# A change to a kernel

A Trainium2 kernel in Tile for eight cores. Each change is traced through the code before it is run; then its result is given, and at the end why.

## The inputs

From the reference program:

~~~python
kernel_name = 'mk_xattn_ffn_d2_seqx_r4_cc5652'
~~~

The reference program's inputs, by name, type and shape, before any split over the cores:

~~~text
x: bfloat16 [8, 512, 256]
ctx_1024: bfloat16 [8, 64, 256]
mask_Bx1x1xS2_ff0: bfloat16 [8, 1, 1, 64]
L0_xattn_wq: bfloat16 [256, 256]
L0_xattn_bq: bfloat16 [256]
L0_xattn_wk: bfloat16 [256, 256]
L0_xattn_bk: bfloat16 [256]
L0_xattn_wv: bfloat16 [256, 256]
L0_xattn_bv: bfloat16 [256]
L0_xattn_wo: bfloat16 [256, 256]
L0_xattn_bo: bfloat16 [256]
L0_ffn_w_router: bfloat16 [256]
L0_ffn_w_block: bfloat16 [256, 256]
L1_xattn_Wq: bfloat16 [256, 256]
L1_xattn_bq: bfloat16 [256]
L1_xattn_Wk: bfloat16 [256, 256]
L1_xattn_bk: bfloat16 [256]
L1_xattn_Wv: bfloat16 [256, 256]
L1_xattn_bv: bfloat16 [256]
L1_xattn_Wo: bfloat16 [256, 256]
L1_xattn_bo: bfloat16 [256]
L1_ffn_gate_w: bfloat16 [8, 256]
L1_ffn_gate_up_proj: bfloat16 [8, 2048, 256]
L1_ffn_down_proj: bfloat16 [8, 256, 1024]
~~~

## The kernel

This version passes the check below.

~~~python
import contextlib
import numpy as np
import ml_dtypes
import concourse.bass as bass
from concourse import mybir
from concourse.dve_ops import TENSOR_TENSOR_REDUCE
from concourse.libnrt import CoreAddress, logical_to_physical_core_id
from concourse.replica_groups import get_dma_mask_from_physical
A = mybir.AluOpType
F = mybir.ActivationFunctionType
AX = mybir.AxisListType
f32 = mybir.dt.float32
f16 = mybir.dt.float16
bf16 = mybir.dt.bfloat16
GROUPS = [list(range(8))]
C8 = ("core_a", "core_b", "hbm")
def input_shard_spec():
    return {
        "x": (C8, None, None),
        "ctx_1024": (C8, None, None),
        "mask_Bx1x1xS2_ff0": (C8, None, None, None),
        "L1_ffn_gate_up_proj": (C8, None, None),
        "L1_ffn_down_proj": (C8, None, None),
    }
def _consts():
    p = np.arange(128)[:, None]
    c = np.arange(128)[None, :]
    ident = (p == c).astype(np.float32)
    kmask = 0.25 * (p // 16 == np.arange(8)[None, :])
    m2 = ((p >= 64) == (np.arange(32)[None, :] >= 16)).astype(np.float32)
    ind = np.zeros((128, 8, 128), np.float32)
    for j in range(8):
        ind[:, j, :] = -1.0 * ((p < 96) & (p % 32 == 1 + 2 * j + (c >= 64)))
    ones = np.ones((128, 128), np.float32)
    tri = (p < c).astype(np.float32)
    return np.concatenate([ident, kmask, m2, ind.reshape(128, -1), ones, tri], 1).astype(ml_dtypes.bfloat16)
def kernel(tc, ins, outs):
    nc = tc.nc
    out = outs[0]
    cst = nc.inline_tensor(_consts(), name="cst_tab")
    iot = nc.inline_tensor(np.arange(1, 513, dtype=np.float16)[None, :], name="iota_tab")
    NCST = cst.shape[1]
    with tc.tile_pool(name="wp", bufs=1) as wp, tc.tile_pool(name="sp", bufs=1) as sp, \
            tc.tile_pool(name="tp", bufs=2) as tp, tc.tile_pool(name="dp", bufs=1, space=bass.MemoryType.DRAM) as dp, contextlib.ExitStack() as front:
        ps = front.enter_context(tc.tile_pool(name="ps", bufs=2, space=bass.MemoryType.PSUM))
        order = {}
        def seq(i):
            e = i.ins.engine
            if e in order:
                tc.add_manual_dep(i.ins, order[e].ins.name, mybir.DependencyInfo(mybir.DependencyClass.NoSync, mybir.DependencyReason.DATA))
            order[e] = i
            return i
        class InOrder:
            def __init__(self, eng):
                self.eng = eng
            def __getattr__(self, name):
                f = getattr(self.eng, name)
                return lambda *a, **k: seq(f(*a, **k))
        V, S, T, G = InOrder(nc.vector), InOrder(nc.scalar), InOrder(nc.tensor), InOrder(nc.gpsimd)
        def psS(dt=f32, n=1024):
            return ps.tile([128, n], dt, name="psS", tag="S", bufs=2)
        def psA(dt=f32, n=512):
            return ps.tile([128, n], dt, name="psA", tag="a", bufs=3)
        def psW(dt=f32, n=512):
            return ps.tile([128, n], dt, name="psW", tag="w", bufs=1)
        S.preload_act_table_set("natural_log_exp_and_others")
        wz = sp.tile([128, 512], bf16, name="wz", tag="jk2")
        V.memset(wz[:], 0.0)
        wzp = psW()
        for _ in range(8):
            T.matmul(wzp[:], lhsT=wz[:, 0:128], rhs=wz[:], start=True, stop=True)
        xb = sp.tile([128, 4, 256], bf16, name="xb", tag="xh", bufs=3)
        xsrc = ins["x"].rearrange("b (p j) d -> p (b j) d", p=128)
        nc.sync.dma_start(out=xb[:, 0:2], in_=xsrc[:, 0:2])
        nc.sync.dma_start(out=xb[:, 2:4], in_=xsrc[:, 2:4])
        ck = sp.tile([128, 168], bf16, name="ck")
        nc.scalar.dma_start(out=ck[:], in_=cst[:, 0:168])
        cx = sp.tile([64, 256], bf16, name="cx")
        nc.sync.dma_start(out=cx[:], in_=ins["ctx_1024"].rearrange("b k d -> (b k) d"))
        wraw = [sp.tile([128, 4, 2, 256], bf16, name="wraw0", tag="wr0"), sp.tile([128, 6, 2, 256], bf16, name="wraw1", tag="wr1")]
        wtr = sp.tile([128, 4, 2, 256], bf16, name="wtr", tag="wtr")
        slots = {"L0_xattn_wk": (0, 0), "L0_xattn_wq": (0, 1), "L0_xattn_wv": (0, 2), "L0_xattn_wo": (0, 3), "L0_ffn_w_block": (1, 4),
                 "L1_xattn_Wk": (1, 0), "L1_xattn_Wq": (1, 1), "L1_xattn_Wv": (1, 2), "L1_xattn_Wo": (1, 3)}
        def load_w(name, eng):
            a, b = slots[name]
            t = wraw[a][:, b]
            eng.dma_start(out=t, in_=ins[name].rearrange("(a p) d -> p a d", p=128))
            return t
        def load_col(name, eng):
            t = wp.tile([128, 2], bf16, name="c_" + name)
            eng.dma_start(out=t[:], in_=ins[name].rearrange("(a p) -> p a", p=128))
            return t
        def load_row(name, eng):
            t = wp.tile([128, 256], bf16, name="r_" + name)
            eng.dma_start(out=t[:], in_=ins[name][:].unsqueeze(0).to_broadcast([128, 256]))
            return t
        def load_row1(name, eng):
            t = wp.tile([1, 256], bf16, name="r_" + name)
            eng.dma_start(out=t[:], in_=ins[name][:].unsqueeze(0))
            return t
        wk0 = load_w("L0_xattn_wk", nc.scalar)
        wq0 = load_w("L0_xattn_wq", nc.scalar)
        bk0 = load_col("L0_xattn_bk", nc.sync)
        bq0 = load_col("L0_xattn_bq", nc.sync)
        gur = sp.tile([128, 16, 256], bf16, name="gur", tag="pT", bufs=2)
        gsrc = ins["L1_ffn_gate_up_proj"].rearrange("e (a p) d -> p (e a) d", p=128)
        nc.sync.dma_start(out=gur[:, 0:8], in_=gsrc[:, 0:8])
        nc.sync.dma_start(out=gur[:, 8:16], in_=gsrc[:, 8:16])
        wv0 = load_w("L0_xattn_wv", nc.sync)
        wo0 = load_w("L0_xattn_wo", nc.sync)
        ck2 = sp.tile([128, NCST - 168], bf16, name="ck2")
        nc.sync.dma_start(out=ck2[:], in_=cst[:, 168:NCST])
        mk = sp.tile([128, 64], bf16, name="mk")
        nc.sync.dma_start(out=mk[:], in_=ins["mask_Bx1x1xS2_ff0"].rearrange("b o q k -> (b o q) k").to_broadcast([128, 64]))
        bv0 = load_row1("L0_xattn_bv", nc.sync)
        bo0 = load_row1("L0_xattn_bo", nc.sync)
        wr = load_row("L0_ffn_w_router", nc.sync)
        wk1 = load_w("L1_xattn_Wk", nc.sync)
        bk1 = load_row1("L1_xattn_bk", nc.sync)
        wb = load_w("L0_ffn_w_block", nc.sync)
        wq1 = load_w("L1_xattn_Wq", nc.sync)
        bq1 = load_col("L1_xattn_bq", nc.sync)
        gw = sp.tile([8, 256], bf16, name="gw")
        nc.sync.dma_start(out=gw[:], in_=ins["L1_ffn_gate_w"][:, :])
        wo1 = load_w("L1_xattn_Wo", nc.sync)
        bo1 = load_row("L1_xattn_bo", nc.sync)
        wv1 = load_w("L1_xattn_Wv", nc.sync)
        bv1 = load_row1("L1_xattn_bv", nc.sync)
        x1 = sp.tile([128, 4, 256], f32, name="x1", tag="xf", bufs=5)
        dnr = sp.tile([128, 2, 1024], bf16, name="dnr", tag="xf", bufs=5)
        nc.sync.dma_start(out=dnr[:], in_=ins["L1_ffn_down_proj"].rearrange("e (a p) d -> p (e a) d", p=128))
        iota = sp.tile([128, 512], f16, name="iota")
        nc.sync.dma_start(out=iota[:], in_=iot[:, :].to_broadcast([128, 512]))
        identb = ck[:, 0:128]
        kmask = ck[:, 128:136]
        m2 = ck[:, 136:168]
        ind = ck2[:, 0:1024].rearrange("p (j c) -> p j c", j=8)
        ones = ck2[:, 1024:1152]
        tri = ck2[:, 1152:1280]
        eps = sp.tile([128, 1], f32, name="eps")
        V.memset(eps[:], 1e-5)
        msb = []
        for L in range(2):
            msb.append([])
            for h in range(2):
                t = sp.tile([128, 2, 128], bf16, name="ms%d%d" % (L, h))
                G.memset(t[:], 0.0)
                if L:
                    G.memset(t[:, :, 0:65:32], 1.0)
                msb[-1].append(t)
        ident16 = sp.tile([128, 128], f16, name="ident16")
        ident32 = sp.tile([128, 128], f32, name="ident32")
        m2f = sp.tile([128, 2], f32, name="m2f")
        G.tensor_copy(ident16[:], identb)
        G.tensor_copy(m2f[:], m2[:, 0:32:16])
        def cols_f32(b, name):
            t = sp.tile([128, 2], f32, name=name)
            G.tensor_copy(t[:], b[:])
            return t
        def evac(eng, dst, src):
            if eng is S:
                S.copy(dst, src)
            else:
                eng.tensor_copy(dst, src)
        def transpose_w(w, o, eng, pt):
            for k in range(2):
                for a in range(2):
                    T.transpose(pt[:, k * 256 + a * 128:k * 256 + (a + 1) * 128], w[:, a, k * 128:(k + 1) * 128], identb)
            if eng is not None:
                evac(eng, o.rearrange("p a d -> p (a d)"), pt[:])
        def k_mm(wkT, pk):
            for hh in range(2):
                for k in range(2):
                    T.matmul(pk[:, hh * 64:hh * 64 + 64], lhsT=wkT[:, k, hh * 128:(hh + 1) * 128], rhs=cT[:, k, 0, :], start=(k == 0), stop=(k == 1))
        def spread(kbd, hh, kt, eng):
            eng.tensor_tensor(kbd[:, hh], kt.unsqueeze(1).to_broadcast([128, 8, 64]), kmask.unsqueeze(2).to_broadcast([128, 8, 64]), op=A.mult)
        def prep_v(wvT, bv, pv):
            for k in range(2):
                T.matmul(pv[:, 0:256], lhsT=cT[:, k].rearrange("p r c -> p (r c)"), rhs=wvT[:, k, :], start=(k == 0), stop=False)
            T.matmul(pv[:, 0:256], lhsT=ones[0:1, :], rhs=bv[:], start=False, stop=True)
            return pv
        def place_v(L, pv, eng):
            vbd = wp.tile([128, 8, 34], f16, name="vbd%d" % L)
            G.tensor_copy(vbd[:, :, 32:34], m2[:, 0:32:16].unsqueeze(1).to_broadcast([128, 8, 2]))
            for i in range(2):
                o, src = vbd[:, :, i * 16:(i + 1) * 16], pv[:, 0:256].rearrange("p (j c) -> p j c", j=8)[:, :, i * 16:(i + 1) * 16]
                if eng is S:
                    S.activation(o, src, F.Copy, scale=m2f[:, i:i + 1])
                else:
                    eng.tensor_scalar(o, src, m2f[:, i:i + 1], None, A.mult)
            return vbd
        def stats(x, h, mv, o=0):
            sts = []
            for j in (2 * h - o, 2 * h + 1 - o):
                sts.append(tp.tile([128, 6], f32, name="st", bufs=4))
                V.bn_stats(sts[-1][:], x[:, j, :])
            for i in range(2):
                V.bn_aggr(mv[:, 2 * h + i, :], sts[i][:])
        def psO():
            return psS(f32, 512)[:].rearrange("p (j d) -> p j d", j=2)
        def rstd(mv, rs, a, b):
            S.activation(rs[:, a:b], mv[:, a:b, 1], F.Ln, bias=eps[:])
            S.activation(rs[:, a:b], rs[:, a:b], F.Exp, scale=-0.5)
        def nbias(mv, rs, nb, a, b):
            V.scalar_tensor_tensor(nb[:, a:b], mv[:, a:b, 0], -1.0, rs[:, a:b], A.mult, A.mult)
        def ln_tiles(name):
            return (sp.tile([128, 4, 2], f32, name="mv" + name), sp.tile([128, 4], f32, name="rs" + name),
                    sp.tile([128, 4], f32, name="nb" + name))
        def apply(o, x, rs, nb, j, eng, o_=0):
            src = x[:, j - o_, :]
            if eng is S:
                S.activation(o[:, j, :], src, F.Identity, bias=nb[:, j:j + 1], scale=rs[:, j:j + 1])
            else:
                eng.tensor_scalar(o[:, j, :], src, rs[:, j:j + 1], nb[:, j:j + 1], A.mult, A.add)
        def to_T(xn, o, h, eng):
            pt = psA(f16, 512)
            for k in range(2):
                for i in range(2):
                    T.transpose(pt[:, k * 256 + i * 128:k * 256 + (i + 1) * 128], xn[:, 2 * h + i, k * 128:(k + 1) * 128], ident16[:])
            evac(eng, o[:, :, h * 256:(h + 1) * 256], pt[:].rearrange("p (k c) -> p k c", k=2))
        def q_half(wqT, xT, qT, bqf, h, eng=V):
            pq = (psW() if h else psA(), psA())
            for hh in range(2):
                for k in range(2):
                    T.matmul(pq[hh][:, 0:256], lhsT=wqT[:, k, hh * 128:(hh + 1) * 128], rhs=xT[:, k, h * 256:(h + 1) * 256], start=(k == 0), stop=(k == 1))
            S.activation(qT[:, 0, h * 256:(h + 1) * 256], pq[0][:, 0:256], F.Identity, bias=bqf[:, 0:1])
            if eng is S:
                S.activation(qT[:, 1, h * 256:(h + 1) * 256], pq[1][:, 0:256], F.Identity, bias=bqf[:, 1:2])
            else:
                V.tensor_scalar(qT[:, 1, h * 256:(h + 1) * 256], pq[1][:, 0:256], bqf[:, 1:2], None, A.add)
        def mask_mm(mrow):
            sc = psS()
            for hh in range(2):
                T.matmul(sc[:, hh * 512:(hh + 1) * 512], lhsT=ones, rhs=mrow, start=True, stop=False)
            return sc
        def score_mm(sc, qT, kbd, j, start):
            for hh in range(2):
                T.matmul(sc[:, hh * 512:(hh + 1) * 512], lhsT=qT[:, hh, j * 128:(j + 1) * 128], rhs=kbd[:, hh].rearrange("p h k -> p (h k)"), start=start, stop=True)
        def scores(qT, kbd, mrow, j):
            sc = psS() if mrow is None else mask_mm(mrow)
            score_mm(sc, qT, kbd, j, mrow is None)
            return sc
        def rowmax(o, sc):
            V.tensor_reduce(o, sc[:].rearrange("p (h k) -> p h k", h=16), axis=AX.X, op=A.max)
        def warm(n):
            pt = psW()
            for _ in range(n):
                T.matmul(pt[:], lhsT=ones, rhs=ck2[:, 0:512], start=True, stop=True)
        def max_T(ms, mT, h, eng):
            pm = psA(bf16, 512)
            for i in range(2):
                T.transpose(pm[:, i * 128:(i + 1) * 128], ms[:, i, :], identb)
            evac(eng, mT[:, h * 256:(h + 1) * 256], pm[:, 0:256])
        def exps(kbd, qT, indL, mT, pT, h, hh):
            sT = psS()
            for i in range(4):
                o = sT[:, i * 256:(i + 1) * 256]
                T.matmul(o, lhsT=kbd[:, hh, 2 * i:2 * i + 2, :].rearrange("p h k -> p (h k)"), rhs=qT[:, hh, h * 256:(h + 1) * 256], start=True, stop=False)
                T.matmul(o, lhsT=indL[:, hh * 4 + i, :], rhs=mT[:, h * 256:(h + 1) * 256], start=False, stop=True)
            S.activation(pT[:, hh * 4:hh * 4 + 4, :].rearrange("p a c -> p (a c)"), sT[:], F.Exp)
        def pv_mm(pT, vbd, i):
            pc = psA()
            for jp in range(8):
                T.matmul(pc[:, jp * 34:(jp + 1) * 34], lhsT=pT[:, jp, i * 128:(i + 1) * 128], rhs=vbd[:, jp, :], start=True, stop=True)
            return pc[:, 0:272].rearrange("p (j c) -> p j c", j=8)
        def normalise(pcs, cn, h):
            rds = []
            for i in range(2):
                rds.append(tp.tile([128, 8, 2], f32, name="rdn"))
                V.reciprocal(rds[i][:], pcs[i][:, :, 32:34])
            for i in range(2):
                V.tensor_tensor(cn[:, 2 * h + i, :].rearrange("p (j s c) -> p j s c", j=8, s=2), pcs[i][:, :, 0:32].rearrange("p j (s c) -> p j s c", s=2), rds[i][:].unsqueeze(3).to_broadcast([128, 8, 2, 16]), op=A.mult)
        def o_mm(cT_, woT, po, h):
            for i in range(2):
                for hh in range(2):
                    T.matmul(po[:, i, :], lhsT=cT_[:, hh, (2 * h + i) * 128:(2 * h + i + 1) * 128], rhs=woT[:, hh, :], start=False, stop=(i + hh == 2))
        mine = sp.tile([128, 4096], bf16, name="mine", tag="pT", bufs=2)
        mind = sp.tile([128, 2048], bf16, name="mind", tag="xf", bufs=5)
        every = sp.tile([128, 8, 4096], bf16, name="every", tag="every", bufs=1)
        everd = sp.tile([128, 8, 2048], bf16, name="everd")
        def expert_T(n, pt, eng):
            if n < 4:
                for k in range(2):
                    for i in range(4):
                        T.transpose(pt[:, k * 512 + i * 128:k * 512 + (i + 1) * 128], gur[:, 4 * n + i, k * 128:(k + 1) * 128], identb)
                f = lambda e, a=0, b=1024: evac(e, mine[:, n * 1024 + a:n * 1024 + b], pt[:, a:b])
            else:
                n -= 4
                for q in (2 * n, 2 * n + 1):
                    for i in range(2):
                        for a in range(2):
                            c0 = (q % 2) * 512 + i * 256 + a * 128
                            T.transpose(pt[:, c0:c0 + 128], dnr[:, a, (q * 2 + i) * 128:(q * 2 + i + 1) * 128], identb)
                f = lambda e, a=0, b=1024: evac(e, mind[:, n * 1024 + a:n * 1024 + b], pt[:, a:b])
            if eng is None:
                return f
            f(eng)
        moe = contextlib.ExitStack()
        cc = moe.enter_context(tc.collective(replica_groups=GROUPS, shared_outs=[every[:], everd[:]], sems=3))
        def send(n, dst, src):
            inc = cc.remote_dma_broadcast_einops(dst, src, remote_sem=cc.sems[n], repeat="R p f -> S p R f")
            seq(cc.triggers[-1])
            return inc
        xn0 = sp.tile([128, 4, 256], f16, name="xn0", tag="xh", bufs=3)
        xT0 = sp.tile([128, 2, 512], f16, name="xT0", tag="xT", bufs=2)
        mv, rs, nb = ln_tiles("a0")
        stats(xb, 0, mv)
        rstd(mv, rs, 0, 2)
        stats(xb, 1, mv)
        rstd(mv, rs, 2, 4)
        pt = psA(bf16, 512)
        for k in range(2):
            T.transpose(pt[:, k * 128:k * 128 + 64], cx[:, k * 128:(k + 1) * 128], identb[0:64, 0:64])
        cT = sp.tile([128, 2, 2, 64], bf16, name="cT")
        nbias(mv, rs, nb, 0, 2)
        V.tensor_copy(cT[:], pt[:].rearrange("p (k c) -> p k c", k=4)[:, 0:2, 0:64].unsqueeze(2).to_broadcast([128, 2, 2, 64]))
        apply(xn0, xb, rs, nb, 0, V)
        apply(xn0, xb, rs, nb, 1, V)
        wk0T, wq0T, wv0T, wo0T = (wtr[:, i] for i in range(4))
        transpose_w(wk0, wk0T, S, psA(bf16, 512))
        transpose_w(wq0, wq0T, S, psW(bf16, 512))
        def warm0(n):
            pt = psS()
            for _ in range(n):
                T.matmul(pt[:, 0:512], lhsT=wz[:, 0:128], rhs=wz[:], start=True, stop=True)
        warm0(2)
        nbias(mv, rs, nb, 2, 4)
        pk = psA()
        k_mm(wk0T, pk)
        to_T(xn0, xT0, 0, S)
        warm0(2)
        apply(xn0, xb, rs, nb, 2, V)
        kbd0 = wp.tile([128, 2, 8, 64], f16, name="kbd0")
        kts = [sp.tile([128, 64], f32, name="kt%d" % i) for i in range(2)]
        for hh in (1, 0):
            V.tensor_scalar(kts[hh][:], pk[:, hh * 64:hh * 64 + 64], bk0[:, hh:hh + 1], None, A.add)
        spread(kbd0, 1, kts[1][:], G)
        bqf0 = cols_f32(bq0, "bqf0")
        apply(xn0, xb, rs, nb, 3, V)
        spread(kbd0, 0, kts[0][:], V)
        qT0 = sp.tile([128, 2, 512], f16, name="qT0", tag="qT", bufs=1)
        q_half(wq0T, xT0, qT0, bqf0, 0, S)
        to_T(xn0, xT0, 1, V)
        sc = [scores(qT0, kbd0, None, 0)]
        q_half(wq0T, xT0, qT0, bqf0, 1, S)
        sc.append(scores(qT0, kbd0, None, 1))
        rowmax(msb[0][0][:, 0, 1:17], sc[0])
        rowmax(msb[0][0][:, 1, 1:17], sc[1])
        G.tensor_copy(ident32[:], identb)
        mf = sp.tile([128, 64], f32, name="mf")
        mh = sp.tile([128, 3, 64], bf16, name="mh")
        mr = sp.tile([128, 64], bf16, name="mr")
        ind1 = sp.tile([128, 8, 128], bf16, name="ind1")
        G.memset(mr[:], 0.0)
        G.tensor_scalar(mf[:], mk[:], -1e9, None, A.mult)
        G.tensor_copy(mh[:, 0, :], mf[:])
        G.tensor_tensor(mf[:], mf[:], mh[:, 0, :], op=A.subtract)
        G.tensor_copy(mh[:, 1, :], mf[:])
        G.tensor_tensor(mh[:, 2, :], mf[:], mh[:, 1, :], op=A.subtract)
        for r in range(3):
            G.tensor_copy(mr[32 * r:32 * r + 1, :], mh[32 * r:32 * r + 1, r, :])
        G.tensor_tensor(ind1[:].rearrange("p j (r k) -> p (j r) k", r=2), ind.rearrange("p j (r k) -> p (j r) k", r=2), mr[:].unsqueeze(1).to_broadcast([128, 16, 64]), op=A.add)
        transpose_w(wv0, wv0T, S, psW(bf16, 512))
        sc.append(scores(qT0, kbd0, None, 2))
        expert_T(0, psA(bf16, 1024), S)
        rowmax(msb[0][1][:, 0, 1:17], sc[2])
        mT0 = sp.tile([128, 512], bf16, name="mT0", tag="mT")
        e1 = expert_T(1, psA(bf16, 1024), None)
        max_T(msb[0][0], mT0, 0, S)
        e1(S)
        sc.append(scores(qT0, kbd0, None, 3))
        transpose_w(wo0, wo0T, S, psW(bf16, 512))
        pv0 = prep_v(wv0T, bv0, psA())
        rowmax(msb[0][1][:, 1, 1:17], sc[3])
        inc0 = send(0, every[:, :, 0:2048], mine[:, 0:2048])
        pT0 = [sp.tile([128, 8, 256], f16, name="pT0%d" % h, tag="pTh", bufs=2) for h in range(2)]
        exps(kbd0, qT0, ind, mT0, pT0[0], 0, 0)
        max_T(msb[0][1], mT0, 1, V)
        vbd0 = place_v(0, pv0, V)
        exps(kbd0, qT0, ind, mT0, pT0[0], 0, 1)
        exps(kbd0, qT0, ind, mT0, pT0[1], 1, 0)
        gst = sp.tile([8, 6], f32, name="gst")
        gmv = sp.tile([8, 2], f32, name="gmv")
        V.bn_stats(gst[:], gw[:])
        wst = sp.tile([128, 6], f32, name="wst")
        wmv = sp.tile([128, 2], f32, name="wmv")
        V.bn_stats(wst[:], wr[:])
        V.bn_aggr(gmv[:], gst[:])
        V.bn_aggr(wmv[:], wst[:])
        gwc = sp.tile([8, 256], f32, name="gwc")
        wrc = sp.tile([128, 256], f32, name="wrc")
        G.tensor_scalar(wrc[:], wr[:], wmv[:, 0:1], None, A.subtract)
        bqf1 = cols_f32(bq1, "bqf1")
        exps(kbd0, qT0, ind, mT0, pT0[1], 1, 1)
        pcs = [pv_mm(pT0[0], vbd0, 0), pv_mm(pT0[0], vbd0, 1)]
        V.tensor_scalar(gwc[:], gw[:], gmv[:, 0:1], None, A.subtract)
        gwT = sp.tile([128, 2, 16], f16, name="gwT")
        wgT = sp.tile([128, 2, 16], f16, name="wgT")
        gtmp = sp.tile([128, 2, 16], f32, name="gtmp")
        gt2 = sp.tile([128, 2, 16], f32, name="gt2")
        wo1T = wraw[1][:, 5]
        def gate_prep1():
            pg = psW()
            for k in range(2):
                T.transpose(pg[:, k * 8:k * 8 + 8], gwc[:, k * 128:(k + 1) * 128], ident32[0:8, 0:8])
            S.copy(gtmp[:, :, 0:8], pg[:, 0:16].rearrange("p (k c) -> p k c", k=2))
            G.tensor_copy(gwT[:, :, 0:8], gtmp[:, :, 0:8])
            G.tensor_tensor(gwT[:, :, 8:16], gtmp[:, :, 0:8], gwT[:, :, 0:8], op=A.subtract)
        def gate_prep2(eng):
            pg = psW()
            for f in range(2):
                for k in range(2):
                    T.matmul(pg[:, f * 16:(f + 1) * 16], lhsT=wo1T[:, k, f * 128:(f + 1) * 128], rhs=gwT[:, k, :], start=(k == 0), stop=(k == 1))
            evac(eng, gt2[:], pg[:, 0:32].rearrange("p (k c) -> p k c", k=2))
            G.tensor_tensor(gt2[:, :, 0:8], gt2[:, :, 0:8], gt2[:, :, 8:16], op=A.add)
            G.tensor_copy(wgT[:, :, 0:8], gt2[:, :, 0:8])
            G.tensor_tensor(wgT[:, :, 8:16], gt2[:, :, 0:8], wgT[:, :, 0:8], op=A.subtract)
        cn0 = sp.tile([128, 4, 256], f16, name="cn0", tag="xh", bufs=3)
        cTx0 = sp.tile([128, 2, 512], f16, name="cTx0", tag="cTx", bufs=1)
        def residual0(po, h):
            T.matmul(po[:], lhsT=ones[0:1, :], rhs=bo0[:].unsqueeze(1).to_broadcast([1, 2, 256]), start=True, stop=False)
            for i in range(2):
                T.matmul(po[:, i, :], lhsT=identb, rhs=xb[:, 2 * h + i, :], start=False, stop=False)
        def router(j):
            jk = tp.tile([128, 256], bf16, name="jk", bufs=2)
            V.scalar_tensor_tensor(jk[:], x1[:, j, :], 1.0, wrc[:], A.mult, A.mult, accum_out=raw[:, j:j + 1])
        raw = sp.tile([128, 4], f32, name="raw")
        scr = sp.tile([128, 4], f32, name="scr")
        mv1, rs1, nb1 = ln_tiles("f")
        kbd1 = wp.tile([128, 2, 8, 64], f16, name="kbd1")
        po = [psO()]
        residual0(po[0], 0)
        normalise(pcs, cn0, 0)
        pcs = [pv_mm(pT0[1], vbd0, 0), pv_mm(pT0[1], vbd0, 1)]
        to_T(cn0, cTx0, 0, S)
        po.append(psO())
        residual0(po[1], 1)
        normalise(pcs, cn0, 1)
        o_mm(cTx0, wo0T, po[0], 0)
        to_T(cn0, cTx0, 1, V)
        S.copy(x1[:, 0:2, :], po[0][:])
        stats(po[0], 0, mv1)
        e2 = expert_T(2, psW(bf16, 1024), None)
        e2(S, 0, 512)
        rstd(mv1, rs1, 0, 2)
        o_mm(cTx0, wo0T, po[1], 1)
        S.copy(x1[:, 2:4, :], po[1][:])
        e2(S, 512, 1024)
        kt1 = sp.tile([128, 2, 64], f32, name="kt1")
        pk = psA()
        for hh in range(2):
            T.matmul(pk[:, hh * 64:hh * 64 + 64], lhsT=bk1[0:1, hh * 128:(hh + 1) * 128], rhs=ones[0:1, 0:64], start=True, stop=False)
            for k in range(2):
                T.matmul(pk[:, hh * 64:hh * 64 + 64], lhsT=wk1[:, k, hh * 128:(hh + 1) * 128], rhs=cT[:, k, 0, :], start=False, stop=(k == 1))
        e3 = expert_T(3, psA(bf16, 1024), None)
        S.copy(kt1[:], pk[:, 0:128].rearrange("p (a k) -> p a k", a=2))
        spread(kbd1, 0, kt1[:, 0], G)
        spread(kbd1, 1, kt1[:, 1], G)
        router(0)
        router(1)
        xn1h = sp.tile([128, 4, 256], f16, name="xn1h", tag="xh", bufs=3)
        xT1 = sp.tile([128, 2, 512], f16, name="xT1", tag="xT", bufs=2)
        v1 = sp.tile([128, 4, 256], f32, name="v1", tag="xf", bufs=5)
        ges = [sp.tile([128, 2, 256], f32, name="ge%d" % h, tag="ge%d" % h) for h in range(2)]
        nbias(mv1, rs1, nb1, 0, 2)
        apply(xn1h, x1, rs1, nb1, 0, V)
        apply(xn1h, x1, rs1, nb1, 1, V)
        stats(po[1], 1, mv1, 2)
        to_T(xn1h, xT1, 0, S)
        warm(3)
        rstd(mv1, rs1, 2, 4)
        S.preload_act_table_set("gelu_apprx_tanh_and_others")
        pb = psA()
        def spread_scores(h):
            for j in (2 * h, 2 * h + 1):
                T.transpose(pb[:, j * 128:(j + 1) * 128], scr[:, j:j + 1].to_broadcast([128, 128]), ident32[:])
        def block(h):
            ph = psS(f32, 512)
            for i in range(2):
                j = h * 2 + i
                for k in range(2):
                    T.matmul(ph[:, i * 256:(i + 1) * 256], lhsT=xT1[:, k, j * 128:(j + 1) * 128], rhs=wb[:, k, :], start=(k == 0), stop=(k == 1))
            return ph
        def v1_add(j):
            G.tensor_tensor(v1[:, j, :], x1[:, j, :], xn1h[:, j, :], op=A.add)
        def ge_sub(j):
            G.tensor_tensor(ges[j // 2][:, j % 2, :], ges[j // 2][:, j % 2, :], xn1h[:, j, :], op=A.subtract)
        phs = [block(0)]
        V.tensor_tensor(scr[:, 0:2], raw[:, 0:2], rs1[:, 0:2], op=A.mult)
        router(2)
        router(3)
        spread_scores(0)
        warm(1)
        nbias(mv1, rs1, nb1, 2, 4)
        apply(xn1h, x1, rs1, nb1, 2, V)
        apply(xn1h, x1, rs1, nb1, 3, V)
        V.tensor_tensor(scr[:, 2:4], raw[:, 2:4], rs1[:, 2:4], op=A.mult)
        v1_add(0)
        v1_add(1)
        v1_add(2)
        S.activation(ges[0][:].rearrange("p a d -> p (a d)"), phs[0][:], F.Gelu_apprx_tanh)
        e3(S)
        inc1 = send(1, every[:, :, 2048:4096], mine[:, 2048:4096])
        to_T(xn1h, xT1, 1, V)
        spread_scores(1)
        ge_sub(0)
        ge_sub(1)
        v1_add(3)
        phs.append(block(1))
        S.activation(ges[1][:].rearrange("p a d -> p (a d)"), phs[1][:], F.Gelu_apprx_tanh)
        gate_prep1()
        S.preload_act_table_set("natural_log_exp_and_others")
        ge_sub(2)
        ge_sub(3)
        rank = sp.tile([128, 4], f32, name="rank")
        sel = sp.tile([128, 4], f32, name="sel")
        def ranks(h, between=lambda: None):
            for j in (2 * h, 2 * h + 1):
                if j % 2:
                    between()
                jk2 = sp.tile([128, 512], bf16, name="jk2%d" % j, tag="jk2" if j % 2 else "jk3")
                V.tensor_scalar(jk2[:], pb[:], scr[:, j:j + 1], 0.0, A.is_gt, A.add, accum_out=rank[:, j:j + 1])
            V.tensor_scalar(sel[:, 2 * h:2 * h + 2], rank[:, 2 * h:2 * h + 2], 383.5, None, A.is_lt)
        ranks(0)
        warm(2)
        x2 = sp.tile([128, 4, 256], f32, name="x2", tag="xf", bufs=5)
        mv2, rs2, nb2 = ln_tiles("a1")
        def merge(j):
            V.scalar_tensor_tensor(x2[:, j, :], ges[j // 2][:, j % 2, :], sel[:, j:j + 1], v1[:, j, :], A.mult, A.add)
        merge(0)
        merge(1)
        stats(x2, 0, mv2)
        xr1 = sp.tile([128, 4, 256], f32, name="xr1", tag="xf", bufs=5)
        x3 = sp.tile([128, 4, 256], f32, name="x3", tag="xf", bufs=5)
        xn2 = sp.tile([128, 4, 256], f16, name="xn2", tag="xh", bufs=3)
        xT2 = sp.tile([128, 2, 512], f16, name="xT2", tag="xT", bufs=2)
        hl = sp.tile([128, 2, 4, 256], f16, name="hl", tag="pT", bufs=2)
        mrow = mr[:].unsqueeze(1).to_broadcast([128, 8, 64])
        def split_residual(j):
            G.tensor_tensor(xr1[:, j, :], x2[:, j, :], bo1[:], op=A.add)
            G.tensor_copy(hl[:, 0, j, :], xr1[:, j, :])
            G.tensor_tensor(hl[:, 1, j, :], xr1[:, j, :], hl[:, 0, j, :], op=A.subtract)
        rstd(mv2, rs2, 0, 2)
        ranks(1, lambda: (nbias(mv2, rs2, nb2, 0, 2), apply(xn2, x2, rs2, nb2, 1, V)))
        sc = [mask_mm(mrow), mask_mm(mrow)]
        transpose_w(wo1, wo1T, None, pwo := psA(bf16, 512))
        pv1 = prep_v(wv1, bv1, psA())
        warm(3)
        apply(xn2, x2, rs2, nb2, 0, S)
        evac(S, wo1T.rearrange("p a d -> p (a d)"), pwo[:])
        vbd1 = place_v(1, pv1, S)
        merge(2)
        merge(3)
        stats(x2, 1, mv2)
        to_T(xn2, xT2, 0, S)
        qT1 = sp.tile([128, 2, 512], f16, name="qT1", tag="qT", bufs=1)
        q_half(wq1, xT2, qT1, bqf1, 0, S)
        rstd(mv2, rs2, 2, 4)
        e4 = expert_T(4, psA(bf16, 1024), None)
        nbias(mv2, rs2, nb2, 2, 4)
        apply(xn2, x2, rs2, nb2, 3, S)
        e4(S, 0, 512)
        apply(xn2, x2, rs2, nb2, 2, V)
        score_mm(sc[0], qT1, kbd1, 0, False)
        score_mm(sc[1], qT1, kbd1, 1, False)
        to_T(xn2, xT2, 1, S)
        e4(S, 512, 1024)
        e5 = expert_T(5, psA(bf16, 1024), None)
        q_half(wq1, xT2, qT1, bqf1, 1, S)
        e5(S)
        mx = [sp.tile([128, 2, 16], f32, name="mx%d" % h) for h in range(2)]
        r1 = [sp.tile([128, 2, 16], f32, name="r1%d" % h) for h in range(2)]
        def split_max(h):
            ms = msb[1][h]
            G.tensor_copy(ms[:, :, 1:17], mx[h][:])
            G.tensor_tensor(r1[h][:], mx[h][:], ms[:, :, 1:17], op=A.subtract)
            G.tensor_copy(ms[:, :, 33:49], r1[h][:])
            G.tensor_tensor(ms[:, :, 65:81], r1[h][:], ms[:, :, 33:49], op=A.subtract)
        for j in range(4):
            split_residual(j)
        rowmax(mx[0][:, 0, :], sc[0])
        rowmax(mx[0][:, 1, :], sc[1])
        split_max(0)
        xhl = [sp.tile([128, 2, 2, 256], f16, name="xhl%d" % h, tag="ge%d" % h) for h in range(2)]
        def residual_T(h, part, eng, pt):
            for k in range(2):
                for i in range(2):
                    T.transpose(pt[:, k * 256 + i * 128:k * 256 + (i + 1) * 128], hl[:, part, 2 * h + i, k * 128:(k + 1) * 128], ident16[:])
            evac(eng, xhl[h][:, part].rearrange("p k c -> p (k c)"), pt[:])
        mT1 = sp.tile([128, 512], bf16, name="mT1", tag="mT")
        sc.append(scores(qT1, kbd1, mrow, 2))
        rowmax(mx[1][:, 0, :], sc[2])
        residual_T(0, 0, S, psW(f16, 512))
        sc.append(scores(qT1, kbd1, mrow, 3))
        inc2 = send(2, everd[:], mind[:])
        max_T(msb[1][0], mT1, 0, S)
        residual_T(0, 1, S, psA(f16, 512))
        rowmax(mx[1][:, 1, :], sc[3])
        split_max(1)
        pT1 = [sp.tile([128, 8, 256], f16, name="pT1%d" % h, tag="pTh", bufs=2) for h in range(2)]
        exps(kbd1, qT1, ind1, mT1, pT1[0], 0, 0)
        residual_T(1, 0, V, psA(f16, 512))
        exps(kbd1, qT1, ind1, mT1, pT1[0], 0, 1)
        max_T(msb[1][1], mT1, 1, V)
        residual_T(1, 1, V, psW(f16, 512))
        exps(kbd1, qT1, ind1, mT1, pT1[1], 1, 0)
        gate_prep2(V)
        exps(kbd1, qT1, ind1, mT1, pT1[1], 1, 1)
        pcs = [pv_mm(pT1[0], vbd1, 0), pv_mm(pT1[0], vbd1, 1)]
        po = []
        def residual1(h):
            po.append(psO())
            for part in range(2):
                T.matmul(po[h][:], lhsT=ident16[:], rhs=hl[:, part, 2 * h:2 * h + 2, :], start=(part == 0), stop=False)
        residual1(0)
        cn1 = sp.tile([128, 4, 256], f16, name="cn1", tag="xh", bufs=3)
        cTx1 = sp.tile([128, 2, 512], f16, name="cTx1", tag="cTx", bufs=1)
        lg = sp.tile([128, 4, 8], f32, name="lg")
        top = sp.tile([128, 4, 8], f32, name="top")
        def gate(h):
            pl = psW()
            for i in range(2):
                j = 2 * h + i
                mm = [(xhl[h][:, part, k, i * 128:(i + 1) * 128], gwT[:, k, :]) for part in range(2) for k in range(2)]
                mm += [(cTx1[:, hh, j * 128:(j + 1) * 128], wgT[:, hh, :]) for hh in range(2)]
                for n, (l, r) in enumerate(mm):
                    T.matmul(pl[:, i * 16:(i + 1) * 16], lhsT=l, rhs=r, start=(n == 0), stop=(n == len(mm) - 1))
            V.tensor_reduce(lg[:, 2 * h:2 * h + 2, :], pl[:, 0:32].rearrange("p (a s e) -> p a e s", a=2, s=2), axis=AX.X, op=A.add)
            for j in (2 * h, 2 * h + 1):
                V.max(top[:, j, :], lg[:, j, :])
        normalise(pcs, cn1, 0)
        pcs = [pv_mm(pT1[1], vbd1, 0), pv_mm(pT1[1], vbd1, 1)]
        to_T(cn1, cTx1, 0, S)
        residual1(1)
        normalise(pcs, cn1, 1)
        gate(0)
        to_T(cn1, cTx1, 1, V)
        o_mm(cTx1, wo1, po[0], 0)
        S.copy(x3[:, 0:2, :], po[0][:])
        mv3, rs3, nb3 = ln_tiles("g")
        gate(1)
        sl = sp.tile([128, 4, 8], f32, name="sl")
        slb = sp.tile([128, 4, 8], bf16, name="slb")
        yl2 = sp.tile([128, 2, 2, 512], bf16, name="yl", tag="wtr")
        G.memset(yl2[:], 0.0)
        wt = sp.tile([128, 2, 4, 2], f32, name="wt")
        G.iota(wt[:, :, :, 0], pattern=[[0, 2], [128, 4]], base=1, channel_multiplier=1, allow_small_or_imprecise_dtypes=True)
        e1 = sp.tile([128, 4, 8], f32, name="e1")
        V.tensor_tensor(slb[:], lg[:], top[:, :, 1:2].to_broadcast([128, 4, 8]), op=A.is_ge)
        stats(x3, 0, mv3)
        pr = psA()
        o_mm(cTx1, wo1, po[1], 1)
        for j in range(4):
            T.matmul(pr[:, 32:40], lhsT=ones, rhs=slb[:, j, :], start=(j == 0), stop=(j == 3))
        T.matmul(pr[:, 0:32], lhsT=tri, rhs=slb[:].rearrange("p j e -> p (j e)"), start=True, stop=False)
        for j in range(3):
            T.matmul(pr[:, 8 * (j + 1):32], lhsT=ones, rhs=slb[:, j:j + 1, :].to_broadcast([128, 3 - j, 8]), start=False, stop=(j == 2))
        warm(15)
        S.copy(x3[:, 2:4, :], po[1][:])
        rstd(mv3, rs3, 0, 2)
        V.tensor_tensor(sl[:], lg[:], top[:, :, 1:2].to_broadcast([128, 4, 8]), op=A.is_ge)
        ni = sp.tile([1, 8], mybir.dt.int32, name="ni")
        V.tensor_scalar(ni[:], pr[0:1, 32:40], 1.0, None, A.max)
        rl = sp.tile([128, 4, 8], f32, name="rl")
        V.scalar_tensor_tensor(rl[:], pr[:, 0:32].rearrange("p (j e) -> p j e", j=4), 1.0, sl[:], A.add, A.mult)
        cn8 = sp.tile([128, 8], f32, name="cn8")
        V.tensor_copy(cn8[:], pr[:, 32:40])
        sts = [tp.tile([128, 6], f32, name="st", bufs=4) for _ in range(2)]
        V.bn_stats(sts[0][:], x3[:, 2, :])
        nbias(mv3, rs3, nb3, 0, 2)
        V.bn_stats(sts[1][:], x3[:, 3, :])
        for i in range(2):
            V.bn_aggr(mv3[:, 2 + i, :], sts[i][:])
        xn3h = sp.tile([128, 4, 256], bf16, name="xn3h", tag="xh", bufs=3)
        apply(xn3h, x3, rs3, nb3, 0, S)
        rstd(mv3, rs3, 2, 4)
        apply(xn3h, x3, rs3, nb3, 1, S)
        ET = mybir.EngineType
        def counts(engines):
            _, cnt = nc.values_load_multi_w_load_instructions(ni[0:1, 0:8], engines=engines, min_val=1, max_val=512, skip_runtime_bounds_check_because='counts are clamped when they are written')
            return cnt
        def shapes(eng_, cnt):
            lst = []
            for q in range(2):
                rr = [eng_.shape_register(q * 4 + i) for i in range(4)]
                eng_.move_shape(rr, [[(1, cnt[q * 4 + i])] for i in range(4)])
                lst += rr
            return lst
        sV = shapes(nc.vector, counts([ET.DVE]))
        P = [sp.tile([128, 4, 512], bf16, name="P%d" % i, tag="pTh", bufs=2) for i in range(2)]
        def onehot(e, tiles=range(4)):
            for j in tiles:
                seq(nc.vector.tensor_scalar(P[e % 2][:, j, :].shape_from_register(sV[e]), iota[:, 0:512].shape_from_register(sV[e]), rl[:, j, e:e + 1], None, A.is_equal))
        onehot(0, (0, 1, 2))
        nbias(mv3, rs3, nb3, 2, 4)
        onehot(0, (3,))
        apply(xn3h, x3, rs3, nb3, 2, V)
        apply(xn3h, x3, rs3, nb3, 3, V)
        S.preload_act_table_set("silu_and_others")
        o2 = sp.tile([128, 3, 8], f32, name="o2")
        off = o2[:, 1, :]
        oi = sp.tile([1, 8], mybir.dt.int32, name="oi")
        G.memset(o2[:, 0, 0:1], 0.0)
        G.tensor_copy(o2[:, 0, 1:8], cn8[:, 0:7])
        for i, d in enumerate((1, 2, 4)):
            a_, b_ = o2[:, i % 2, :], o2[:, (i + 1) % 2, :]
            G.tensor_copy(b_[:, 0:d], a_[:, 0:d])
            G.tensor_tensor(b_[:, d:8], a_[:, d:8], a_[:, 0:8 - d], op=A.add)
        G.tensor_scalar(oi[:], off[0:1, :], 1024.0, None, A.min)
        offs = nc.values_load_multi_w_load_instructions(oi[0:1, 0:8], engines=[ET.DVE], min_val=0, max_val=1024, skip_runtime_bounds_check_because='counts are clamped when they are written')[1]
        dd = sp.tile([128, 4], f32, name="dd")
        gk = sp.tile([128, 4, 8], f32, name="gk")
        g1 = sp.tile([128, 2, 4, 8], f32, name="g1")
        gs = sp.tile([128, 2, 4], f32, name="gs")
        gi = [sp.tile([128, 2, 4], mybir.dt.uint32, name="gi%d" % i) for i in range(2)]
        w2 = sp.tile([128, 4], f32, name="w2")
        G.tensor_tensor(dd[:], top[:, :, 1], top[:, :, 0], op=A.subtract)
        G.tensor_tensor(dd[:], dd[:], rs3[:], op=A.mult)
        S.activation(w2[:], dd[:], F.Tanh, scale=0.5)
        V.tensor_tensor(e1[:], lg[:], top[:, :, 0:1].to_broadcast([128, 4, 8]), op=A.is_ge)
        G.tensor_tensor(gk[:], rl[:], off.unsqueeze(1).to_broadcast([128, 4, 8]), op=A.add)
        G.tensor_tensor(sl[:], sl[:], e1[:], op=A.subtract)
        G.tensor_tensor(g1[:, 0], gk[:], e1[:], op=A.mult)
        G.tensor_tensor(g1[:, 1], gk[:], sl[:], op=A.mult)
        for n in (4, 2):
            G.tensor_tensor(g1[:, :, :, 0:n], g1[:, :, :, 0:n], g1[:, :, :, n:2 * n], op=A.add)
        G.tensor_tensor(gs[:], g1[:, :, :, 0], g1[:, :, :, 1], op=A.add)
        G.tensor_scalar(wt[:, 0, :, 1], w2[:], -0.5, 0.5, A.mult, A.add)
        G.tensor_scalar(wt[:, 1, :, 1], w2[:], 0.5, 0.5, A.mult, A.add)
        G.tensor_scalar(gs[:], gs[:], -1.0, 1023.0, A.add, A.min)
        idx = sp.tile([128, 8], mybir.dt.uint32, name="idx")
        G.tensor_copy(gi[0][:], gs[:])
        cnt = counts([ET.PE, ET.Activation])
        sT, s1 = shapes(nc.tensor, cnt), shapes(nc.scalar, cnt)
        V, S, T, G = nc.vector, nc.scalar, nc.tensor, nc.gpsimd
        cc.wait_inc(cc.sems[0], inc0, acquire=[every[:, :, 0:2048]])
        cc.wait_inc(cc.sems[1], inc1, acquire=[every[:, :, 2048:4096]])
        cc.wait_inc(cc.sems[2], inc2, acquire=[everd[:]])
        moe.close()
        front.close()
        ps2 = front.enter_context(tc.tile_pool(name="ps2", bufs=2, space=bass.MemoryType.PSUM))
        pg0 = ps2.tile([128, 2, 512], f32, name="psG", tag="gu", bufs=3)
        def psY(dt=f32, n=512):
            return ps2.tile([128, n], dt, name="psY", tag="y", bufs=2)
        xg = [sp.tile([128, 2, 512], bf16, name="xg%d" % i, tag=t, bufs=1) for i, t in enumerate(("qT", "cTx"))]
        sgt = [sp.tile([128, 2, 512], bf16, name="sg%d" % i, tag="xT", bufs=2) for i in range(2)]
        actt = [sp.tile([128, 8, 512], bf16, name="act%d" % i, tag="pT", bufs=2) for i in range(2)]
        yl = [yl2[:, i] for i in range(2)]
        yT = sp.tile([128, 2, 1536], bf16, name="yT", tag="wr1")
        def gather(e, eng):
            for k in range(2):
                px = psY()
                for j in range(4):
                    seq(T.matmul(px[:].shape_from_register(sT[e]), lhsT=xn3h[:, j, k * 128:(k + 1) * 128], rhs=P[e % 2][:, j, :].shape_from_register(sT[e]), start=(j == 0), stop=(j == 3)))
                o = xg[e % 2][:, k, :]
                if eng is S:
                    seq(S.activation(o.shape_from_register(s1[e]), px[:].shape_from_register(s1[e]), F.Copy))
                else:
                    seq(V.tensor_copy(o.shape_from_register(sV[e]), px[:].shape_from_register(sV[e])))
        def gate_up(e, it):
            sg = sgt[it // 2 % 2][:, it % 2, :]
            pg = ps2.tile([128, 2, 512], f32, name="psG", tag="gu", bufs=3) if e + it else pg0
            for half in range(2):
                for k in range(2):
                    c0 = (half * 2 + it // 4) * 1024 + k * 512 + it % 4 * 128
                    seq(T.matmul(pg[:, half, :].shape_from_register(sT[e]), lhsT=every[:, e, c0:c0 + 128], rhs=xg[e % 2][:, k, :].shape_from_register(sT[e]), start=(k == 0), stop=(k == 1)))
            seq(S.activation(sg.shape_from_register(s1[e]), pg[:, 0, :].shape_from_register(s1[e]), F.Silu))
            seq(V.custom_op(TENSOR_TENSOR_REDUCE, out=actt[e % 2][:, it, :].shape_from_register(sV[e]), in0=pg[:, 1, :].shape_from_register(sV[e]), in1=sg.shape_from_register(sV[e]), s1=1.0))
        def down(e):
            for k in range(2):
                py = psY()
                for it in range(8):
                    seq(T.matmul(py[:].shape_from_register(sT[e]), lhsT=everd[:, e, it * 256 + k * 128:it * 256 + (k + 1) * 128], rhs=actt[e % 2][:, it, :].shape_from_register(sT[e]), start=(it == 0), stop=(it == 7)))
                seq(S.activation(yl[e % 2][:, k, :].shape_from_register(s1[e]), py[:].shape_from_register(s1[e]), F.Copy))
        def pack(e):
            seq(V.tensor_copy(yT[:, :, bass.ds(offs[e], 512)], yl[e % 2]))
        PT = [sp.tile([128, 4, 512], f16, name="PT%d" % i, tag="xf", bufs=5) for i in range(2)]
        def slot_table():
            seq(nc.vector.tensor_scalar(gi[1][:], gi[0][:], 7, None, A.logical_shift_right))
            seq(nc.vector.tensor_scalar(gi[0][:], gi[0][:], 127, 3, A.bitwise_and, A.logical_shift_left))
            seq(nc.vector.tensor_tensor(idx[:], gi[0][:].rearrange("p a j -> p (a j)"), gi[1][:].rearrange("p a j -> p (a j)"), op=A.bitwise_or))
            tab = dp.tile([1024, 2], f32, name="tab")
            puts = []
            for n in range(8):
                puts.append(seq(G.indirect_dma_start(out=tab[:, :], out_offset=bass.IndirectOffsetOnAxis(ap=idx[:, n:n + 1], axis=0), in_=wt[:, n // 4, n % 4, :], in_offset=None)))
                for p_ in puts[:-1]:
                    tc.declare_no_dep(puts[-1].ins, p_.ins, reason="the rows are distinct")
            tw = sp.tile([128, 8, 2], f32, name="tw")
            got = nc.sync.dma_start(out=tw[:], in_=tab[:].rearrange("(p c) t -> p c t", p=128))
            for p_ in puts:
                tc.add_manual_dep(got.ins, p_.ins.name, mybir.DependencyInfo(mybir.DependencyClass.Sync, mybir.DependencyReason.DATA))
            for c in range(8):
                seq(G.tensor_scalar(PT[c // 4][:, c % 4, :], iota[:], tw[:, c, 0:1], tw[:, c, 1:2], A.is_equal, A.mult))
        fill = {(0, 1): [slot_table]}
        Y = sp.tile([128, 8, 256], bf16, name="Y", tag="wr0")
        def unpack(c, eng):
            pt = psY(bf16, 512)
            for i in range(2):
                for k in range(2):
                    seq(T.transpose(pt[:, i * 256 + k * 128:i * 256 + (k + 1) * 128], yT[:, k, (c + i) * 128:(c + i + 1) * 128], identb))
            o = Y[:, c:c + 2, :]
            src = pt[:].rearrange("p (a d) -> p a d", a=2)
            seq(S.copy(o, src) if eng is S else V.tensor_copy(o, src))
        for n in range(2):
            fill.setdefault((7, 5 + n), []).append(lambda c=2 * n: unpack(c, V))
        gather(0, V)
        onehot(1)
        for e in range(8):
            for it in range(8):
                gate_up(e, it)
                if e and it == 1:
                    down(e - 1)
                if e and it == (3 if e == 7 else 6):
                    pack(e - 1)
                if it == 4 and e < 7:
                    gather(e + 1, S)
                if it % 2 and e < 6:
                    onehot(e + 2, (it // 2,))
                for f in fill.get((e, it), ()):
                    f()
        pgs = [ps2.tile([128, 2, 512], f32, name="psG", tag="gu", bufs=3) for _ in range(3)]
        pos = [p_[:, 0, 0:256] for p_ in pgs] + [pgs[0][:, 1, 0:256]]
        ob = sp.tile([128, 1024], bf16, name="ob", tag="xh", bufs=3)
        def combine(j, half):
            for c in range(4 * half, 4 * half + 4):
                seq(T.matmul(pos[j], lhsT=PT[half][:, c % 4, j * 128:(j + 1) * 128], rhs=Y[:, c, :], start=(c == 0), stop=(c == 7)))
        combine(0, 0)
        down(7)
        pack(7)
        combine(1, 0)
        combine(2, 0)
        unpack(4, V)
        unpack(6, S)
        combine(3, 0)
        for j in range(4):
            combine(j, 1)
            seq(V.tensor_tensor(ob[:, j * 256:(j + 1) * 256], pos[j], x3[:, j, :], op=A.add))
        fin = sp.tile([128, 8, 4, 256], bf16, name="fin", tag="every", bufs=1)
        def peer(arm, r):
            node = arm.logical - arm.logical % 8
            return CoreAddress.from_physical(logical_to_physical_core_id(node + r, arm.node_id_4)), logical_to_physical_core_id(node + r, arm.node_id_4)
        ov = out.rearrange("b (p j) d -> p b j d", p=128)
        with tc.collective(replica_groups=GROUPS, shared_outs=[fin[:]], sems=14) as cc:
            for arm in tc.SwitchCoreId([mybir.EngineType.Pool, mybir.EngineType.SP, mybir.EngineType.Activation]):
                me = arm.logical % 8
                if me:
                    to, phys = peer(arm, 0)
                    mask = get_dma_mask_from_physical(int(arm) % 128, phys)
                    for j in range(4):
                        cc.remote_dma(fin[:, me, j, :], ob[:, j * 256:(j + 1) * 256], remote_sem=cc.sems[me - 1 + j // 2 * 7], pid=to.pnc, routing_id=to.rid, dma_engine_mask=mask)
                else:
                    nc.scalar.dma_start(out=ov[:, 0], in_=ob[:].rearrange("p (j d) -> p j d", j=4))
                    cc.wait_entry_barrier(synchronizes=[fin[:]])
                    for r in range(1, 8):
                        inc = 2 * bin(get_dma_mask_from_physical(peer(arm, r)[1], int(arm) % 128)).count("1")
                        for h in range(2):
                            cc.wait_inc(cc.sems[r - 1 + 7 * h], inc, acquire=[fin[:, r, 2 * h:2 * h + 2]])
                    for r in range(1, 8):
                        eng = (nc.gpsimd, nc.sync, nc.scalar)[r % 3]
                        for h in range(2):
                            eng.dma_start(out=ov[:, r, 2 * h:2 * h + 2], in_=fin[:, r, 2 * h:2 * h + 2])
~~~

## The check

Each version is built for the chip and then run in the instruction-level simulator with its race detector on. The run must end, and the outputs must be finite and agree with the reference within bounds. A version can fail by a data race, a semaphore race, a deadlock, NaN or inf, wrong values, a read of memory that it has not written, or a refusal by the build. The simulator fills memory that was never written with NaN and refuses most reads of bytes that still belong to an earlier tile. Tile gives a tile its slot at its first write; tiles of one tag take their slots in the order in which the code first writes them, while other ready work may be reordered; a deadlock over slots is found when the kernel is built.

## Change 1, to the kernel above

~~~diff
--- before.py
+++ after.py
@@ -253,10 +253,11 @@
             evac(eng, mT[:, h * 256:(h + 1) * 256], pm[:, 0:256])
         def exps(kbd, qT, indL, mT, pT, h, hh):
             sT = psS()
-            for i in range(4):
-                o = sT[:, i * 256:(i + 1) * 256]
-                T.matmul(o, lhsT=kbd[:, hh, 2 * i:2 * i + 2, :].rearrange("p h k -> p (h k)"), rhs=qT[:, hh, h * 256:(h + 1) * 256], start=True, stop=False)
-                T.matmul(o, lhsT=indL[:, hh * 4 + i, :], rhs=mT[:, h * 256:(h + 1) * 256], start=False, stop=True)
+            for pair in ((0, 2), (1, 3)):
+                for i in pair:
+                    T.matmul(sT[:, i * 256:(i + 1) * 256], lhsT=kbd[32 * i:32 * i + 32, hh, 2 * i:2 * i + 2, :].rearrange("p h k -> p (h k)"), rhs=qT[32 * i:32 * i + 32, hh, h * 256:(h + 1) * 256], start=True, stop=False)
+                for i in pair:
+                    T.matmul(sT[:, i * 256:(i + 1) * 256], lhsT=indL[:, hh * 4 + i, :], rhs=mT[:, h * 256:(h + 1) * 256], start=False, stop=True)
             S.activation(pT[:, hh * 4:hh * 4 + 4, :].rearrange("p a c -> p (a c)"), sT[:], F.Exp)
         def pv_mm(pT, vbd, i):
             pc = psA()
@@ -655,7 +656,7 @@
         T.matmul(pr[:, 0:32], lhsT=tri, rhs=slb[:].rearrange("p j e -> p (j e)"), start=True, stop=False)
         for j in range(3):
             T.matmul(pr[:, 8 * (j + 1):32], lhsT=ones, rhs=slb[:, j:j + 1, :].to_broadcast([128, 3 - j, 8]), start=False, stop=(j == 2))
-        warm(15)
+        warm(14)
         S.copy(x3[:, 2:4, :], po[1][:])
         rstd(mv3, rs3, 0, 2)
         V.tensor_tensor(sl[:], lg[:], top[:, :, 1:2].to_broadcast([128, 4, 8]), op=A.is_ge)
@@ -753,7 +754,7 @@
                 for j in range(4):
                     seq(T.matmul(px[:].shape_from_register(sT[e]), lhsT=xn3h[:, j, k * 128:(k + 1) * 128], rhs=P[e % 2][:, j, :].shape_from_register(sT[e]), start=(j == 0), stop=(j == 3)))
                 o = xg[e % 2][:, k, :]
-                if eng is S:
+                if eng[k] is S:
                     seq(S.activation(o.shape_from_register(s1[e]), px[:].shape_from_register(s1[e]), F.Copy))
                 else:
                     seq(V.tensor_copy(o.shape_from_register(sV[e]), px[:].shape_from_register(sV[e])))
@@ -803,7 +804,7 @@
             seq(S.copy(o, src) if eng is S else V.tensor_copy(o, src))
         for n in range(2):
             fill.setdefault((7, 5 + n), []).append(lambda c=2 * n: unpack(c, V))
-        gather(0, V)
+        gather(0, (V, S))
         onehot(1)
         for e in range(8):
             for it in range(8):
@@ -813,7 +814,7 @@
                 if e and it == (3 if e == 7 else 6):
                     pack(e - 1)
                 if it == 4 and e < 7:
-                    gather(e + 1, S)
+                    gather(e + 1, (S, S))
                 if it % 2 and e < 6:
                     onehot(e + 2, (it // 2,))
                 for f in fill.get((e, it), ()):
~~~

### Trace

1. The diff, hunk by hunk.
- `exps`: the loop over i = 0..3 becomes pairs (0, 2) and (1, 3). The score matmul now contracts only partitions 32i..32i+31 of `kbd` and `qT`. The `indL` matmul stays at 128 rows. The buffer is `sT` (tag "S", two banks).
- `warm(15)` becomes `warm(14)`, tag "w", one bank.
- In `gather`, `eng is S` becomes `eng[k] is S`.
- `gather(0, V)` becomes `gather(0, (V, S))`: the k=1 half of `xg[0]` is now written by ScalarE with shape register `s1[0]`.
- `gather(e + 1, S)` becomes `(S, S)`.

2. Is the 32-row contraction the same sum? `spread` writes `kbd[:, hh]` as `kt` times `kmask`, and `kmask = 0.25 * (p // 16 == np.arange(8))`. Head h is therefore nonzero only on partitions 16h..16h+15. The stationary operand takes heads 2i and 2i+1, so its nonzero rows are 32i..32i+31. For i=0 these are rows 0..31, for i=1 rows 32..63, for i=3 heads 6 and 7 on rows 96..127. The dropped products were exact zeros, because `qT` is finite. The values stay the same. Both layers use the same `spread`, so this holds for `kbd1` too.

3. Operand legality. `kbd[32*i:32*i+32, hh, 2*i:2*i+2, :]` is [32, 2, 64], rearranged to [32, 128]. `qT[32*i:32*i+32, hh, h*256:(h+1)*256]` is [32, 256]. Both are f16 and start at the same partition, one of 0, 32, 64, 96, which are the row tile positions the Trainium skill's TensorE page names for packing small-K matmuls. The output is 128 partitions by 256 fp32, 1024 bytes, inside one bank.

4. Banks. `psS()` is [128, 1024] f32 = 4096 bytes = two banks. i=0 covers bytes 0..1023 and i=1 bytes 1024..2047, both in the first bank. i=2 and i=3 lie in the second. PSUM totals remain 2*2 + 3 + 1 = 8 banks.

5. Do two row tiles write one bank at once? The Trainium skill's PSUM page warns that two TensorE writes from different row tiles into one bank and quadrant collide, and queue order alone does not prevent that. The issue order by hand is:
- score 0: rows 0..31, first bank
- score 2: rows 64..95, second bank
- ind 0: rows 0..127, first bank
- ind 2: rows 0..127, second bank
- score 1: rows 32..63, first bank
- score 3: rows 96..127, second bank
- ind 1: all rows, first bank
- ind 3: all rows, second bank.

The two scores that can overlap in a pair use disjoint row groups but different banks. ind 0 needs row group 0, which score 0 occupies, so it streams behind score 0 through shared array rows. It likewise shares row group 2 with score 2. Score 1 returns to the first bank only after two full-height matmuls, both of which use its row group 1. Scores 0 and 1 are never neighbours.

6. What about score 2 followed by ind 0, and score 3 followed by ind 1? These pairs target different banks. ind 2 after score 2 shares rows 64..95 with it; ind 3 after score 3 shares rows 96..127. ind 2 and score 3 share rows 96..127 and the second bank. Every pair that shares a bank either shares a row group or has a full-height matmul between it.

7. Accumulation bits. Score 0 has `start=True` and clears the first bank's bits, then sets columns 0..255. Score 2 does so in the second bank only. ind 0 has `start=False` and finds its bits set, so it adds. ind 2 adds likewise. Score 1 then clears the first bank's bits again. The group in columns 0..255 is already closed by ind 0, and only bits are cleared, not data. ind 1 adds on columns 256..511. No group is open across another's `start=True` in its bank. Had the order been 0, 1 then ind 0, ind 0 would have overwritten; the pairs (0, 2) and (1, 3) avoid that.

8. Neighbours of `exps` on TensorE. Before the first call in layer 0 stands `prep_v`, whose last matmul has one row (`ones[0:1, :]`), writing a "a" bank. Score 2 might overlap it, but writes a different bank. Between calls stand `max_T` transposes or the previous call's ind 3, all 128 rows high. In layer 1 the neighbours are `residual_T` transposes and `gate_prep2`, also 128 rows. The Exp reads all of `sT` after ind 3; all four column blocks are written: pairs (0, 2) and (1, 3) cover 0..3.

9. `warm(14)`: 14 matmuls into one "w" tile nobody reads, each `start=True`. One fewer changes no dependency and no tile count.

10. `gather` names. `V, S, T, G = nc.vector, nc.scalar, nc.tensor, nc.gpsimd` runs before the calls, and `gather` reads the same enclosing `S`. With (V, S), `eng[0] is S` is false, giving `V.tensor_copy`; `eng[1] is S` is true. With (S, S) both halves go to ScalarE, as before. There are two calls in the code and both pass tuples, so no engine object is indexed.

11. Is `s1[0]` loaded before its new first use? `sT, s1 = shapes(nc.tensor, cnt), shapes(nc.scalar, cnt)` comes after `counts([ET.PE, ET.Activation])`, above `gather`. Its count comes from the same `ni` as `sT[0]` and `sV[0]`. The columns that the matmul writes, the ones ScalarE copies and the ones `gate_up` reads are the same count n in 1..512. No unwritten column is read.

12. Could the new ScalarE copy deadlock? Its inputs are four matmuls over `xn3h`, `P[0]`. Those need `apply` (ScalarE for tiles 0 and 1, VectorE for 2 and 3) and `onehot(0)`. All are issued earlier, and `seq` puts the copy behind the Tanh and in front of the first Silu. `psY` has two slots, and k=0 and k=1 take one each, so neither evacuation waits for the other. The `xg[0]` tile is first written by VectorE at k=0; the ScalarE write at k=1 targets other columns of the same slot, whose former user `qT1` finished with `exps`. Tile supplies the waits from both writers to the matmuls of `gate_up(0, 0)`.

13. Collisions and tables. VectorE reads the k=0 bank and ScalarE the k=1 bank, which are separate tiles. `F.Copy` is a filler function present in every table set, so running it before the first Silu asks for no set change.

14. Weighing. No certain fault was found. The riskiest new access is score 1 writing the first bank of `sT` from row group 1 after score 0 wrote it from row group 0. It is closed by `for pair in ((0, 2), (1, 3)):` with the full-height `indL` matmuls between. A remaining doubt is how strictly a checker treats row tiles in one bank, or a start at partition 96. The forecast is a pass.

Verdict before the run: it passes the check (chance of passing: 84 in 100).

### Result

The version failed with a data race.

~~~text
concourse.bass_interp.WorkerRaceCondition: Worker process crashed during simulation: 1 (exit code 1), 2 (exit code 1), 3 (exit code 1), 4 (exit code 1), 5 (exit code 1), 6 (exit code 1), 7 (exit code 1), 8 (exit code 1)
Worker 1 raised bass_rust.PsumBankConflict: PSUM bank conflict (core 0): PE WRITE(psS_363) and the earlier PE WRITE(psS_363) both use PSUM bank 4, partitions 0-31, and nothing orders them: the earlier instruction is PE instruction #160 and engine PE is only synchronized with PE instructions through #140. PSUM collision: two Tensor Engine matmuls from different row tiles (stationary operands at SBUF partitions 0 and 32, tiling mode 32x128) write the same PSUM bank quadrant (partitions 0-127 and 0-127) without ordering. The PE array runs different row tiles of one tiling mode concurrently; on tr [cut]
Prior Instruction I-364 :  PE Matmult wait:S[DVE_88]>=24 out=[dt.float32@psS_363_set:[[1024, 128], [1, 256]]] in=[dt.float16@qT0_265_set:[[1024, 32], [1, 256]], dt.float16@kbd0_255_set:[[1024, 32], [1, 128]]] start_tensor_calc=True stop_tensor_calc=False tile_size=(32, 128) tile_position=(0, 0) ldweights=False  layer=timed_kernel
Current Instruction I-368 :  PE Matmult out=[dt.float32@psS_363_set+256:[[1024, 128], [1, 256]]] in=[dt.float16@qT0_265_set+32768:[[1024, 32], [1, 256]], dt.float16@kbd0_255_set+32896:[[1024, 32], [1, 128]]] start_tensor_calc=True stop_tensor_calc=False tile_size=(32, 128) tile_position=(32, 0) ldweights=False  layer=timed_kernel
Prior Instruction Traceback:
File "kernel.py", line 378, in kernel
exps(kbd0, qT0, ind, mT0, pT0[0], 0, 0)
File "kernel.py", line 258, in exps
T.matmul(sT[:, i * 256:(i + 1) * 256], lhsT=kbd[32 * i:32 * i + 32, hh, 2 * i:2 * i + 2, :].rearrange("p h k -> p (h k)"), rhs=qT[32 * i:32 * i + 32, hh, h * 256:(h + 1) * 256], start=True, stop=False)
~~~

## Trying a fix

The message names two writes to PSUM bank 4: I-364, tile_position (0, 0), and I-368, at +256 columns with tile_position (32, 0). Both have tile_size (32, 128). In the first call of `exps` these are the scores of i=0 and i=1, both in the first bank of `sT`. The changed score line gives each i its own row tile, but `sT` has two banks for four i. The `indL` matmuls between them supply no synchronisation: the earlier write is PE instruction #160 and PE is synchronized only through #140. Scores 2 and 3 repeat the slip in the second bank. The tail of the explanation is cut. This repair gives the scores in each bank one row tile. Heads 0..3 occupy rows 0..63 and heads 4..7 rows 64..127, so 64-row slices do this without more PSUM. The one line in `exps` serves both layers.

~~~diff
--- before.py
+++ after.py
@@ -256,5 +256,5 @@
             for pair in ((0, 2), (1, 3)):
                 for i in pair:
-                    T.matmul(sT[:, i * 256:(i + 1) * 256], lhsT=kbd[32 * i:32 * i + 32, hh, 2 * i:2 * i + 2, :].rearrange("p h k -> p (h k)"), rhs=qT[32 * i:32 * i + 32, hh, h * 256:(h + 1) * 256], start=True, stop=False)
+                    T.matmul(sT[:, i * 256:(i + 1) * 256], lhsT=kbd[i // 2 * 64:i // 2 * 64 + 64, hh, 2 * i:2 * i + 2, :].rearrange("p h k -> p (h k)"), rhs=qT[i // 2 * 64:i // 2 * 64 + 64, hh, h * 256:(h + 1) * 256], start=True, stop=False)
                 for i in pair:
                     T.matmul(sT[:, i * 256:(i + 1) * 256], lhsT=indL[:, hh * 4 + i, :], rhs=mT[:, h * 256:(h + 1) * 256], start=False, stop=True)
~~~

Scores 0 and 1 now share the row tile at partition 0 and the first bank; scores 2 and 3 share the tile at 64 and the second. The halves keep every nonzero row, and the pair order still closes one group before the next `start=True`. PSUM stays at 8 banks. The remaining risk is a full-height `indL` write beside a row tile, though the run passed such writes before I-368, and a later fault in `gather`. A pass is likely. Chance of passing: 87 in 100.

The patched version passed the check.

The pass confirms that one 64-row tile per bank of `sT` satisfies the check in both layers; the patched version was not run on a chip. The patch cures the fault and adds no wait. It gives up the 32-row contraction: each score now reads 64 rows, and two row tiles replace four. The pair order stays, as do `warm(14)` and the `gather` hunks, which no run tested alone. The code shows no other place to mend.

## Why change 1 failed

The deciding rule is printed in the message and on the Trainium skill's PSUM page: two row tiles of one tiling mode may not write one bank and quadrant unordered, and queue order is not that order. Before the change each score matmul in `exps` contracted all 128 partitions, so `sT` had no second row tile.

Harm on a chip is unclear: the PSUM page measures error 1004 for real row-tile collisions, but whether two 128-row matmuls already keep these scores apart in time was not run.

The trace in hindsight. Step 5 went wrong. It named the exact pair and the exact rule, noted that queue order alone does not prevent the collision, then closed the question with "Score 1 returns to the first bank only after two full-height matmuls". It took shared array rows for ordering. No other engine touches `sT` between score 0 and score 1. The `indL` matmuls may wait for the evacuation into `mT`, but that evacuation depends on earlier transposes, not on score 0. Listing the waits between the two scores would have shown none that covers the first.

Step 6 repeats the assumption in its last sentence, and scores 2 and 3 form the same kind of pair in the second bank. Step 14 ranked the right access as riskiest, then accepted the pair loop as its close.

Step 8 looks at the neighbours of the `exps` calls. They settle nothing about the pairs inside one call. Two calls that reuse a slot of tag "S" are kept apart by the Exp that reads it.

The head arithmetic of step 2 and the accumulation bits of step 7 hold, and the patched version rests on both.

To carry over. When a change slices a matmul's contraction into row tiles, list every pair of different row tiles of one tiling mode that write one PSUM bank and quadrant, and look for a real wait between them; full-height matmuls in between did not satisfy this checker. Where there is no wait, give each bank and quadrant a single row tile.
